# A change to a kernel

A Trainium2 kernel in raw Bass. Each change is traced through the code before it is run; then its result is given, and at the end why.

## The inputs

From the reference program:

~~~python
kernel_name = 'mk_gnn_resnorm_d4_gnn_r8_66adf8'
~~~

The reference program's inputs, by name, type and shape:

~~~text
x: float32 [6250, 64]
src: int32 [206250]
dst: int32 [206250]
edge_attr_16: float32 [206250, 16]
edge_attr_64: float32 [206250, 64]
edge_weight: float32 [206250]
L0_gnn_emb_ea: float32 [16, 64]
L0_gnn_Wl0: float32 [64, 64]
L0_gnn_bl0: float32 [64]
L0_gnn_Wr0: float32 [64, 64]
L0_gnn_Wl1: float32 [64, 64]
L0_gnn_bl1: float32 [64]
L0_gnn_Wr1: float32 [64, 64]
L0_gnn_Wl2: float32 [64, 64]
L0_gnn_bl2: float32 [64]
L0_gnn_Wr2: float32 [64, 64]
L1_gnn_W1_0: float32 [64, 64]
L1_gnn_W2_0: float32 [64, 64]
L1_gnn_W1_1: float32 [64, 64]
L1_gnn_W2_1: float32 [64, 64]
L3_gnn_W1: float32 [64, 64]
L3_gnn_as1: float32 [8, 8]
L3_gnn_ad1: float32 [8, 8]
L3_gnn_b1: float32 [64]
L3_gnn_W2: float32 [64, 64]
L3_gnn_as2: float32 [8, 8]
L3_gnn_ad2: float32 [8, 8]
L3_gnn_b2: float32 [64]
L3_gnn_W3: float32 [64, 64]
L3_gnn_as3: float32 [8, 8]
L3_gnn_ad3: float32 [8, 8]
L3_gnn_b3: float32 [64]
~~~

## The kernel

This version passes the check below. Parts that the changes do not touch are left out, as marked.

~~~python
import itertools
import numpy as np
import concourse.bass as bass
from concourse import mybir
from concourse.alu_op_type import AluOpType as ALU
from contextlib import ExitStack
F32 = mybir.dt.float32
B16 = mybir.dt.bfloat16
I32 = mybir.dt.int32
ACT = mybir.ActivationFunctionType
AX = mybir.AxisListType.X
N, E, D, EA, H, C = 6250, 206250, 64, 16, 8, 8
P = 128
G = 7
GE = G * P
NG = -(-E // GE)
# ... lines 17 to 19 left out
NP = NCH * CH
TC = CH // P
# ... lines 22 to 24 left out
R = 3
RR = 6
# ... lines 27 to 32 left out
TS = NP // P
GB = 4
SL = 112
MW = 120
NBK = 46
PC = 4
NPC = TS // PC
# ... lines 40 to 48 left out
GC = 13
NGC = TS // GC
# ... lines 51 to 54 left out
def ds(start, size):
    return bass.ds(start, size)
# ... lines 57 to 60 left out
        self.handle, self.base = handle, 0
    def at(self, count):
        return self.base + count
    def done(self, total):
        self.base += total
def due(count):
    return not isinstance(count, int) or count > 0
class Chain:
    def __init__(self, engine, sem):
        self.engine, self.sem, self.n, self.offset, self.per = engine, sem, 0, 0, 0
    def __call__(self, ins):
        self.n += 1
        ins.then_inc(self.sem.handle, 1)
        self.engine.wait_ge(self.sem.handle, self.sem.at(self.offset + self.n))
    def mark(self, ins):
        self.n += 1
        ins.then_inc(self.sem.handle, 1)
    def join(self):
        self.engine.wait_ge(self.sem.handle, self.sem.at(self.offset + self.n))
# ... lines 80 to 82 left out
def build(nc, A, out):
    ctx = ExitStack()
    with ctx:
        def sb(name, shape, dt=F32):
            return ctx.enter_context(nc.sbuf_tensor(name, shape, dt))
        def sem(name):
            return Sem(ctx.enter_context(nc.semaphore(name)))
        def dram(name, shape):
            return nc.dram_tensor(name, shape, F32, kind="Internal").ap()
        node_table = dram("node_table", (NP, D))
# ... lines 93 to 98 stand in the diff
        X = sb("X", [P, NP // P, D])
        drel = sb("drel", [P, NG, G])
        wgt = sb("wgt", [P, NG, G])
# ... lines 102 to 106 left out
        bad16 = sb("bad16", [P, 1], B16)
        off1 = sb("off1", [P, GB * NBK])
        blockbase = sb("blockbase", [P, NBK])
# ... lines 110 to 116 left out
        ident16 = sb("ident16", [P, P], B16)
        earlier16 = sb("earlier16", [P, P], B16)
        ones16 = sb("ones16", [P, P], B16)
        part1 = sb("part1", [P, 1])
# ... lines 121 to 143 left out
        work = sb("work", [P, 3 * R * GE])
# ... lines 145 to 169 left out
        def lay(region, sizes):
            at, rings = 0, []
            for n, size in sizes:
                rings.append([region[:, at + i * size:at + (i + 1) * size] for i in range(n)])
                at += n * size
            assert at <= region.shape[1]
            return rings
# ... lines 177 to 183 stand in the diff
        rem, remb, ranks = rem3
        blocks = lay(work[:], [(NGC, GC * MW)])[0] + lay(xT[:], [(NGC, GC * MW)])[0]
        NBL = len(blocks)
        hot = sb("hot", [P, GB * G, TS], B16)
        totals = sb("totals", [P, TS])
        in_bins = sb("in_bins", [P, TS], B16)
# ... lines 190 to 197 left out
        both = spare_y[:, 0:GT * (TS + GT)].rearrange("p (j n) -> p j n", n=TS + GT)
        same, sooner = [spare_y[:, GT * (TS + GT) + i * GT * GT // 2:GT * (TS + GT) + (i + 1) * GT * GT // 2].bitcast(B16
                        ).rearrange("p (j n) -> p j n", n=GT) for i in range(2)]
        fars = [[far[0], far[1]], [far[2], scratch[:, 0:GE]]]
        window8 = [extra[0:H, i * WIN:(i + 1) * WIN] for i in range(7)]
        apart = scratch[:, 2 * GE:]
        spread_outs = [apart[0:H, 2 * P * i:2 * P * (i + 1)].rearrange("h (v w) -> h v w", v=2) for i in range(2)]
        gat_rings = ([subcol[:], extra[:, 8 * WIN:8 * WIN + NSUB]],
                     [rep[:], scratch[:, GE:2 * GE].rearrange("p (j e) -> p j e", e=P)],
# ... lines 207 to 210 left out
                     [work[:, 2 * R * GE + 2 * i * P:2 * R * GE + 2 * (i + 1) * P] for i in range(RR)],
                     [work[:, 2 * R * GE + 2 * i * P:2 * R * GE + 2 * (i + 1) * P].bitcast(I32) for i in range(RR, RR + R)])
        scores = ctx.enter_context(nc.psum_tensor("scores", [P, 1024], F32))
        scores2 = ctx.enter_context(nc.psum_tensor("scores2", [P, 1024], F32))
        bank = {i: ctx.enter_context(nc.psum_tensor(f"bank{i}", [P, 512], F32)) for i in [4, 5, 6, 7]}
        bank[0], bank[1], bank[2], bank[3] = scores2[:, 0:512], scores2[:, 512:1024], scores[:, 0:512], scores[:, 512:1024]
        score_banks = [scores, scores2]
        s_load = sem("inputs_loaded")
        s_ve = sem("vector_chain")
        s_ac = sem("scalar_done")
        s_pe = sem("tensor_done")
        s_po = sem("pool_done")
        s_tab = sem("table_written")
# ... lines 224 to 230 stand in the diff
        s_attr64 = [sem(f"wide_attributes_loaded{i}") for i in range(R)]
        s_ids = [sem(f"sources_loaded{i}") for i in range(2)]
        s_blank = [sem(f"bins_blanked{i}") for i in range(2)]
# ... lines 234 to 242 stand in the diff
                 "pick_ready", "winmax_ready", "shift_ready", "colsT_ready", "avm_ready", "res_ready", "wide_ready",
                 "edge_ready", "z_done", "zpos_ready", "p_ready", "selT_ready",
                 "once", "prod_ready", "mean_ready", "cleared", "nodes_ready", "tile_ready", "x_ready", "act_ready", "kept",
                 "root_asked", "root_done", "scored", "gtile_ready", "back_ready", "taken", "scaled", "inverted", "count_ready"]
        q = {n: sem(n) for n in names}
        earlier = work[:, R * GE:R * GE + P]
        loads = [(ident[:], A["c_ident"]), (counts[:], A["c_counts"]), (earlier, A["c_earlier"]), (part[:], A["c_part"]), (part32[:], A["c_part32"]), (quad[:], A["c_quad"]), (subnode[:], A["c_subnode"]),
                 (pick[:], A["c_pick"]), (heads[:], A["c_heads"]), (widen[:], A["c_widen"]),
                 (denom[:], A["c_denom"]), (counted[:], A["c_counted"]), (blk[:], A["c_blk"]), (emb[:], A["emb"]), (wgt[:], A["wgt"]),
                 (X[:], A["x"].rearrange("(p t) d -> p t d", t=TS)),
# ... lines 253 to 257 left out
        group_dst = accT[0:PART, 0:PARTS * GE].bitcast(I32)
# ... lines 259 to 352 left out
        def slot_total(s, ring, n=NG):
            return n // ring + (s < n % ring)
        def turn(s, it):
            return it * (RR // R) + s // R
        token_vector_vector = sem("token_vector_to_vector")
        token_vector_scalar = sem("token_vector_to_scalar")
        token_scalar_vector = sem("token_scalar_to_vector")
        token_vector_tensor = sem("token_vector_to_tensor")
        token_tensor_vector = sem("token_tensor_to_vector")
        token_tensor_scalar = sem("token_tensor_to_scalar")
        token_scalar_tensor = sem("token_scalar_to_tensor")
        f_load, f_ea, f_scores, f_rep, f_done = [sem(f"further_{n}") for n in
# ... lines 365 to 372 left out
        def further(engine, group, window=None, closing=None, whole=0, opening=None):
# ... lines 374 to 405 left out
        def sum_further(name, table, attr, aux):
            n_load = 1 + attr + aux
            f_rows = sem(f"{name}_further_rows_loaded")
# ... lines 409 to 485 left out
        def gat_further(name):
            f_rows = sem(f"{name}_further_rows_loaded")
            with nc.Block() as block:
# ... lines 489 to 539 left out
                def _(ac):
# ... lines 541 to 546 left out
                    def window(g, k, start):
# ... lines 548 to 556 left out
                        nc.scalar.activation(avm[:], bank[6][0:WIN, 64:64 + 2 * H], ACT.Copy).then_inc(token_scalar_tensor.handle, 1)
# ... lines 558 to 631 left out
        def laps(per, u, it, j, ring):
            k = per * u + j
            return k % ring, it * (per * UB // ring) + k // ring
        def wait(engine, *pairs):
            some = [(s, c) for s, c in pairs if due(c)]
            for s, c in some:
                engine.wait_ge(s.handle, s.at(c))
            if some:
                engine.sem_inc(s_passed.handle, 1)
        def sage_pass(name, table, nodes, B, per, first_pass=False):
            g0, n1 = GB * B, NG - GB * B
# ... lines 643 to 649 stand in the diff
            add_at = 2 if first_pass else 4
            at_bin = [1, 4, 7, 10]
            at_aux = [2, 4, 6, 9, 11]
            assert len(at_plain) == per and n1 - per * B in (0, 1)
            spare = list(range(per * B, n1))
            pieces = NPC * B
            cellf = [c.rearrange("p (k w) -> p k w", w=PW) for c in cells]
            payf = [c.rearrange("p (k w) -> p k w", w=PW) for c in pays]
            lo16 = [c.bitcast(B16).rearrange("p (k w) -> p k w", w=2 * PW)[0:SL, :, 2 * D + 1:2 * D + 2] for c in pays]
            binf = [c.rearrange("p (j w) -> p j w", w=PW) for c in pay]
            spread, adj_sum = [bank[2], bank[1]], bank[4]
            joint = [bank[3]] if first_pass else [bank[3], bank[4]]
            sums = [bank[5]] if first_pass else [bank[5], bank[7]]
# ... lines 663 to 665 left out
            rank_sum = bank[0][:, G * D:G * D + TS]
            stored = bins[0:NBK * SL * TS, :].rearrange("(b p t) w -> b p (t w)", p=SL, t=TS)
            def acc_of(b, j):
                return (per + 1) * b + j
            def spot(b, u, it, i, n):
                return (*after(b, u, it, (i + n) // NPC), (i + n) % NPC)
            def binned_ahead(b):
                return first_pass and not (isinstance(b, int) and b + LEAD >= B)
            with nc.Block() as block:
                @block.sync
                def _(sp):
                    def plain_loads(b, u, it, j):
                        n = per * b + j
                        s, lap = laps(per, u, it, j, RR)
                        wait(sp, (s_rows[s], 16 * G * lap))
                        sp.dma_start(idx[s][:], A["src"][ds(n + g0, 1), :, :].rearrange("o p j -> (o p) j")
                                     ).then_inc(s_idx[s].handle, 16)
                        a, lap = laps(per, u, it, j, AR)
# ... lines 684 to 695 left out
                    def aux_load(b, u, it, j):
                        g = (GB + per) * b + j
                        s, lap = laps(GB + per, u, it, j, R)
# ... lines 699 to 707 stand in the diff
                                        source_load(*ahead[:2])
                                    if i in at_bin:
                                        bin_load(ahead[0], at_bin.index(i))
                                if i in at_aux:
                                    aux_load(b, u, it, at_aux.index(i))
                            if i in at_plain and not (isinstance(b, int) and b == B - 1):
                                plain_loads(*after(b, u, it, 1), at_plain.index(i))
                    if first_pass:
                        for b in range(LEAD):
# ... lines 717 to 722 stand in the diff
                    end = after(B - 1, (B - 1) % UB, (B - 1) // UB, 1)
                    for n in spare:
                        plain_loads(*end, 0)
                    if first_pass:
                        aux_load(*end, 0)
                @block.gpsimd
                def _(po):
# ... lines 730 to 737 left out
                    def half(u, b):
                        return 16 * (b // 2 + 1) if isinstance(b, int) else 8 * (b - u % 2) + 16
                    def gather(b, u, it, j):
                        n = per * b + j
                        s, lap = laps(per, u, it, j, RR)
                        wait(po, (s_idx[s], 16 * lap + 16), (q["rows_free"], n - RR + 1))
# ... lines 744 to 752 left out
                    if first_pass:
# ... lines 754 to 756 left out
                    for n in spare:
                        gather(*after(B - 1, (B - 1) % UB, (B - 1) // UB, 1), 0)
                @block.tensor
# ... lines 760 to 771 stand in the diff
                                                    nodes[:, i * PC + c, :], start=True, stop=True)
                        last.then_inc(q["fetched"].handle, 1)
                    def adjacency(b, u, i):
                        qn, k = NPC * b + i, NPC * u + i
                        wait(pe, (q["weighed"], qn + 1), (q["far_hot_ready"], qn + 1), (q["adj_out_ready"], qn))
                        for c in range(PC):
                            last = nc.tensor.matmul(adj_sum[:, c * MW:(c + 1) * MW], turned[k % R][0:SL, c * P:(c + 1) * P],
                                                    far_hot[k % RR][0:SL, c * MW:(c + 1) * MW], start=True, stop=True)
                        last.then_inc(q["adj_ready"].handle, 1)
                    def add_cells(b, u, i):
                        qn, k = NPC * b + i, NPC * u + i
                        wait(pe, (q["cells_ready"], qn + 1), (q["far_hot_ready"], qn + 1),
                             *([(q["accumulated"], (per + 1) * (b - SR + 1))] if i == 0 else []))
                        for c in range(PC):
                            last = nc.tensor.matmul(sums[u % SR][0:width, 0:MW], cellf[k % RR][0:SL, c, 0:width],
                                                    far_hot[k % RR][0:SL, c * MW:(c + 1) * MW],
                                                    start=i == 0 and c == 0, stop=i == NPC - 1 and c == PC - 1)
                        last.then_inc(q["cells_summed"].handle, 1)
                    def spot_before(b, u, it, i):
                        return (b, u, i - 1) if i else (*after(b, u, it, -1)[:2], NPC - 1)
                    def plain_ea(b, u, it, j):
                        n = per * b + j
                        a, lap = laps(per, u, it, j, AR)
                        wait(pe, (s_attr[a], 16 * lap + 16), (q["rows_free"], n - len(ea_banks) + 1),
# ... lines 796 to 800 left out
                    def plain_sums(b, u, it, j):
                        n = per * b + j
                        s, lap = laps(per, u, it, j, RR)
# ... lines 804 to 813 left out
                    def plain_event(b, u, it, j):
                        plain_ea(b, u, it, j)
                        if not (first_pass or isinstance(b, int) and b == 0 and j == 0):
# ... lines 817 to 826 left out
                    def aux_event(b, u, it, j):
                        g = (GB + per) * b + j
                        s, lap = laps(GB + per, u, it, j, R)
                        wait(pe, (s_attr64[s], 16 * lap + 16), (q["auxsel_ready"], g + 1), (q["auxacc_done"], g))
# ... lines 831 to 833 left out
                                                    start=c == 0, stop=c == G - 1)
                        last.then_inc(q["aux_ready"].handle, 1)
                    def body(b, u, it):
# ... lines 837 to 845 stand in the diff
                                if i in at_aux:
                                    aux_event(b, u, it, at_aux.index(i))
                            if i in at_plain:
                                plain_event(b, u, it, at_plain.index(i))
                            if first_pass and i == at_sums:
                                plain_sums(b, u, it, 0)
                            begun = isinstance(b, int) and b == 0
                            if first_pass and not (begun and i < 2):
# ... lines 854 to 861 left out
                                    add_cells(*spot_before(b, u, it, k))
                    if first_pass:
# ... lines 864 to 871 stand in the diff
                        adjacency(B - 1, (B - 1) % UB, NPC - 1)
                    add_cells(B - 1, (B - 1) % UB, NPC - 1)
# ... lines 874 to 876 left out
                    if first_pass:
                        aux_event(*end, 0)
                    plain_sums(*((*end, 0) if spare else plain_before(*end, 0)))
                @block.vector
# ... lines 881 to 889 stand in the diff
                                                bc(payf[s][0:SL, :, D + 1], [SL, PC, MW], 2), ALU.is_equal).then_inc(q["far_hot_ready"].handle, 1)
                    def join(qn, k, s):
                        wait(ve, (q["fetched"], qn + 1), (q["cells_summed"], qn - RR + 1))
                        nc.vector.tensor_tensor(cellf[s][0:SL, :, 0:D], joint[k % JR][0:SL, 0:PC * D].rearrange("p (c d) -> p c d", d=D),
                                                payf[s][0:SL, :, 0:D], ALU.add).then_inc(q["joined"].handle, 1)
                    def turned_cells(qn, k, s):
                        wait(ve, (q["adj_ready"], qn - R + 1))
                        nc.vector.tensor_tensor(turned[k % R][0:SL, :].rearrange("p (c m) -> p c m", m=P), bc(counts[0:SL, 1:P + 1], [SL, PC, P], 1),
                                                bc(payf[s][0:SL, :, D], [SL, PC, P], 2), ALU.is_equal).then_inc(q["turned_ready"].handle, 1)
                    def add_block(b, u):
                        base = ve.value_load(first_i[0:1, ds(GB * b, 1)], min_val=0, max_val=N)
                        w = accT[0:width, ds(base, MW)]
                        wait(ve, (q["cells_summed"], NPC * (b + 1)), (q["accumulated"], (per + 1) * (b + 1) - 1))
                        nc.vector.tensor_tensor(w, w, sums[u % SR][0:width, 0:MW], ALU.add).then_inc(q["accumulated"].handle, 1)
                    def plain_add(b, u, it, j):
                        n = per * b + j
                        s, lap = laps(per, u, it, j, RR)
                        wait(ve, (q["sum_ready"], n - R + 1))
                        nc.vector.tensor_tensor(sel[s % R][:], bc(iota[:], [P, G, WIN], 1), bc(drel[:, ds(n + g0, 1), :].rearrange("p o j -> p (o j)"), [P, G, WIN], 2),
                                                ALU.is_equal).then_inc(q["sel_ready"].handle, 1)
                        wait(ve, (s_rows[s], 16 * G * (lap + 1)), (q["ea_ready"], n + 1))
                        nc.vector.tensor_tensor(msg[s % R][:, :, 0:D], rows[s][:, :, 0:D],
                                                ea_banks[(per * u + j) % len(ea_banks)][:, 0:G * D].rearrange("p (j d) -> p j d", d=D), ALU.add
                                                ).then_inc(q["rows_free"].handle, 1)
                    def plain_accumulate(b, u, it, j):
                        n = per * b + j
                        s, lap = laps(per, u, it, j, RR)
# ... lines 917 to 927 left out
                    def split(b, u):
                        link.offset = LINKS * b
                        wait(ve, (s_ids[u % 2], 16 * (b // 2 + 1) if isinstance(b, int) else 8 * (b - u % 2) + 16), (q["ranked"], b))
                        link(nc.vector.tensor_scalar(quot[:], ids[u % 2][:], 2521, None, ALU.mult))
                        link(nc.vector.tensor_scalar(quot[:], quot[:], 17, None, ALU.logical_shift_right))
                        nc.vector.scalar_tensor_tensor(rem[:, :], quot[:], -float(TS), ids[u % 2][:], ALU.mult, ALU.add).then_inc(q["ids_split"].handle, 1)
# ... lines 934 to 950 left out
                    def place(b, u):
                        link.offset = LINKS * b
                        wait(ve, (q["ranked"], b + 1), (q["pay_ready"], GB * b + 1), *[(s_binned[r], 16 * G * (b - 1)) for r in range(GB)])
                        link(nc.vector.tensor_tensor(both[:, :, 0:TS], bc(rank_sum, [P, GT, TS], 1), hot[:], ALU.mult))
                        link(nc.vector.tensor_reduce(ranks[:, :], both, AX, ALU.add))
                        nc.vector.scalar_tensor_tensor(slots[u % 2][:], ranks[:, :], float(TS), remb[:, :], ALU.mult, ALU.add
# ... lines 957 to 959 left out
                    def aux_event(b, u, it, j):
                        g, k = (GB + per) * b + j, (GB + per) * u + j
                        wait(ve, (q["aux_ready"], g - 1))
                        nc.vector.tensor_tensor(aux_sel[k % 2][:], bc(iota[:], [P, G, WIN], 1), bc(drel[:, ds(g, 1), :].rearrange("p o j -> p (o j)"), [P, G, WIN], 2),
                                                ALU.is_equal).then_inc(q["auxsel_ready"].handle, 1)
# ... lines 965 to 969 left out
                    def body(b, u, it):
                        ahead = after(b, u, it, LEAD)
                        for i in range(NPC):
                            qn, k = NPC * b + i, NPC * u + i
                            s, lap = laps(NPC, u, it, i, RR)
# ... lines 975 to 982 stand in the diff
                                if i == at_bin[0] + 1:
                                    place(*ahead[:2])
                            if first_pass and i + 1 in at_aux:
                                aux_event(b, u, it, at_aux.index(i + 1))
                            if first_pass and i - 1 in at_aux:
# ... lines 988 to 990 left out
                            if first_pass and i == at_sums + 1:
                                plain_accumulate(b, u, it, 0)
# ... lines 993 to 1004 stand in the diff
                        plain_event(*end, 0)
                    if not spare:
                        plain_accumulate(*after(*end, -1), per - 1)
                    add_block(B - 1, (B - 1) % UB)
                    if first_pass:
# ... lines 1010 to 1014 left out
                def _(ac):
                    def blank(b, u):
                        wait(ac, (s_blank[u % 2], 16 * (b // 2) if isinstance(b, int) else 8 * (b - u % 2)))
                        width8 = TS * PW // 8
                        ac.dma_start(stored[ds(b, 1), :, :].rearrange("o p (c f) -> (o p) c f", c=8),
                                     bc(zeros[0:SL, 0:width8], [SL, 8, width8], 1)).then_inc(s_blank[u % 2].handle, 16)
                    def weigh(qn, k, s):
                        wait(ac, (q["turned_ready"], qn + 1))
                        for c in range(PC):
                            w = turned[k % R][0:SL, c * P:(c + 1) * P]
                            last = nc.scalar.activation(w, w, ACT.Copy, scale=payf[s][0:SL, c, D + 2:D + 3])
                        last.then_inc(q["weighed"].handle, 1)
                    def cells_load(b, u, it, i):
                        qn = NPC * b + i
                        s, lap = laps(NPC, u, it, i, RR)
                        if first_pass and i == 0:
                            wait(ac, *[(s_binned[r], 16 * G * (b + 1)) for r in range(GB)])
                        wait(ac, (q["weighed" if first_pass else "joined"], qn - RR + 1))
                        ac.dma_start(pays[s][0:SL, :], stored[ds(b, 1), :, i * PC * PW:(i + 1) * PC * PW].rearrange("o p f -> (o p) f")
                                     ).then_inc(s_pays[s].handle, 16)
                    def rectify(qn, s):
                        wait(ac, (q["joined"], qn + 1))
                        nc.scalar.activation(cellf[s][0:SL, :, 0:D], cellf[s][0:SL, :, 0:D], ACT.Relu).then_inc(q["cells_ready"].handle, 1)
                    def keep(b, u, it, i):
                        qn = NPC * b + i
                        s, lap = laps(NPC, u, it, i, R)
                        wait(ac, (q["adj_ready"], qn + 1), (s_kept[s], 16 * lap))
# ... lines 1042 to 1047 stand in the diff
                        nc.scalar.activation(binf[r][:, :, 0:D], bank[0][:, 0:G * D].rearrange("p (j d) -> p j d", d=D), ACT.Copy)
                        nc.scalar.activation(binf[r][:, :, D:PW], meta[u % 2][:, r * G:(r + 1) * G, :], ACT.Copy).then_inc(q["pay_ready"].handle, 1)
                    def plain_event(b, u, it, j):
                        n = per * b + j
                        s, lap = laps(per, u, it, j, RR)
                        wait(ac, (q["rows_free"], n + 1))
                        nc.scalar.activation(msg[s % R][:, :, 0:D], msg[s % R][:, :, 0:D], ACT.Relu).then_inc(q["msg_ready"].handle, 1)
                    def body(b, u, it):
                        ahead = after(b, u, it, LEAD)
                        if first_pass and not (isinstance(b, int) and b + LEAD + 1 >= B):
                            blank(b + LEAD + 1, u + LEAD + 1)
                        for i in range(NPC):
                            qn, k = NPC * b + i, NPC * u + i
                            s, lap = laps(NPC, u, it, i, RR)
                            if first_pass and i in at_bin and binned_ahead(b):
                                pack(ahead[0], ahead[1], at_bin.index(i))
                            if i in at_plain:
                                plain_event(b, u, it, at_plain.index(i))
                            rectify(qn, s)
                            if first_pass:
                                weigh(qn, k, s)
                                if i > 1:
# ... lines 1070 to 1075 stand in the diff
                        for b in range(LEAD + 1):
                            blank(b, b)
                        for b in range(LEAD):
                            for r in range(GB):
# ... lines 1080 to 1085 stand in the diff
                        keep(*after(*end, -1), NPC - 2)
                        keep(*after(*end, -1), NPC - 1)
                    for n in spare:
                        plain_event(*end, 0)
# ... lines 1090 to 1102 stand in the diff
            q["accumulated"].done(n1 + B)
# ... lines 1104 to 1109 stand in the diff
        def overflow():
            with nc.Block() as block:
                @block.vector
                def _(ve):
                    link = Chain(ve, s_ve)
                    link(nc.vector.tensor_reduce(bad[:, 0:1], maxrank[:], AX, ALU.max))
                    nc.vector.tensor_scalar(bad16[:], bad[:, 0:1], float(SL), None, ALU.is_ge).then_inc(q["bad_counted"].handle, 1)
# ... lines 1117 to 1126 left out
        def gin_pass(name, table, nodes):
            B, g0 = NBK, GB * NBK
# ... lines 1129 to 1131 left out
            with nc.Block() as block:
                @block.sync
                def _(sp):
                    def load(n, s, lap):
                        wait(sp, (s_rows[s], 16 * G * lap))
# ... lines 1137 to 1141 left out
                def _(po):
                    def gather(n, s, lap):
                        wait(po, (s_idx[s], 16 * lap + 16), (q["msg_ready"], n - RR + 1))
# ... lines 1145 to 1151 left out
                def _(ac):
                    def load(b, u, it):
                        for i in range(NGC):
                            s, lap = laps(NGC, u, it, i, NBL)
                            wait(ac, (q["cells_summed"], NGC * b + i - NBL + 1))
                            ac.dma_start(blocks[s], adj[ds(b, 1), :, i * GC * MW:(i + 1) * GC * MW].rearrange("o p f -> (o p) f")
                                         ).then_inc(s_block[s].handle, 16)
                    over_blocks(load, B)(ac.Fori)
                @block.tensor
                def _(pe):
# ... lines 1162 to 1168 left out
                    def body(b, u, it):
                        for i in range(NGC):
                            s, lap = laps(NGC, u, it, i, NBL)
                            wait(pe, (s_block[s], 16 * lap + 16), *([(q["accumulated"], 2 * (b - 1))] if i == 0 else []))
# ... lines 1173 to 1175 left out
                            last.then_inc(q["cells_summed"].handle, 1)
# ... lines 1177 to 1182 left out
                def _(ve):
                    ready_further(ve)
                    def plain_add(n, s, lap):
                        wait(ve, (q["sum_ready"], n - R + 1))
                        nc.vector.tensor_tensor(sel[s % R][:], bc(iota[:], [P, G, WIN], 1), bc(drel[:, ds(n + g0, 1), :].rearrange("p o j -> p (o j)"), [P, G, WIN], 2),
                                                ALU.is_equal).then_inc(q["sel_ready"].handle, 1)
                        wait(ve, (s_rows[s], 16 * G * (lap + 1)))
# ... lines 1190 to 1197 left out
                    def add_block(b, u):
                        base = ve.value_load(first_i[0:1, ds(GB * b, 1)], min_val=0, max_val=N)
                        w = accT[0:D, ds(base, MW)]
                        wait(ve, (q["cells_summed"], NGC * (b + 1)), (q["accumulated"], 2 * b + 1))
# ... lines 1202 to 1222 left out
        def chunks(fori, body, link=None, peeled=1):
# ... lines 1224 to 1233 left out
            if link is not None:
                assert link.close() == link.per
                link.sem.total = link.per * NCH
# ... lines 1237 to 1290 left out
        def sage_dense(i):
            last_one = i == 2
            with nc.Block() as block:
# ... lines 1294 to 1356 left out
                def _(ac):
                    if i == 0:
                        nc.scalar.activation(auxT[0:1, :], accT[D:D + 1, :], ACT.Copy).then_inc(q["kept"].handle, 1)
                        ac.wait_ge(q["kept"].handle, q["kept"].at(1))
                        for c in range(NCH):
                            ac.wait_ge(q["back_ready"].handle, q["back_ready"].at(c + 1))
                            nc.scalar.activation(chunk(accT, HI, c), flat(turns_out[c % 2][HI, :]), ACT.Copy).then_inc(q["kept"].handle, 1)
# ... lines 1364 to 1456 left out
        def gin_dense1():
            with nc.Block() as block:
# ... lines 1459 to 1518 left out
                def _(ac):
                    def back(c):
# ... lines 1521 to 1523 left out
                        nc.scalar.activation(xbuf[:], bank[3][LO, :], ACT.Copy).then_inc(q["x_ready"].handle, 1)
# ... lines 1525 to 1546 left out
        def gat_dense(k, nxt):
            bias = col["gb" + k]
            with nc.Block() as block:
# ... lines 1550 to 1626 left out
                def _(sp):
                    if nxt:
                        attend_sp(sp)
                    else:
                        whole = N // TS
                        rows_of = out[0:whole * TS, :].rearrange("(p t) d -> p t d", t=TS)
                        def body(c, left=0):
                            sp.wait_ge(q["tile_ready"].handle, q["tile_ready"].at(c + 1))
                            sp.sem_inc(s_passed.handle, 1)
                            if left:
                                row = whole * TS + c * TC
                                sp.dma_start(out[row:row + left, :].rearrange("(o t) d -> o t d", o=1), tbuf[whole:whole + 1, 0:left, :]).then_inc(s_out.handle, 16)
# ... lines 1639 to 1650 left out
        def gat_pass(name):
# ... lines 1652 to 1670 left out
            with nc.Block() as block:
                @block.sync
                def _(sp):
                    def ask(g, s, it):
                        lap = rounds(s, it, RR)
# ... lines 1676 to 1681 left out
                    def body(g, s, it):
# ... lines 1683 to 1688 left out
                        sp.dma_start(bufA[s % R][:].bitcast(I32), A["dst_rows"][ds(g, 1), :].broadcast_to([P, GE])
                                     ).then_inc(s_bA[s % R].handle, 16)
                        for h, n in enumerate(QUADS):
                            tiles_of = A["dst_rows"][ds(g, 1), h * QUAD * P:(h * QUAD + n) * P].rearrange("o (j e) -> (o j) e", e=P)
                            sp.dma_start(quads[s % R][0:n * WIN, h * P:(h + 1) * P], bc(tiles_of, [n, WIN, P], 1)
                                         ).then_inc(s_bA[s % R].handle, 16)
# ... lines 1695 to 1764 left out
                def _(ac):
# ... lines 1766 to 1779 left out
                    def distances(g, s, it):
                        ac.wait_ge(s_bA[s % R].handle, s_bA[s % R].at(rounds(s, it, R) * BLOADS + BLOADS))
# ... lines 1782 to 1805 left out
                def _(ve):
# ... lines 1807 to 1841 left out
                    def chosen(g, s, it):
# ... lines 1843 to 1845 left out
                        nc.vector.tensor_tensor(sel[s % R][:], bc(iota[:], [P, G, WIN], 1),
                                                bc(drel[:, ds(g, 1), :].rearrange("p o j -> p (o j)"), [P, G, WIN], 2),
                                                ALU.is_equal).then_inc(q["sel_ready"].handle, 1)
# ... lines 1849 to 1855 left out
                    def turned_choice(g, s, it):
                        ve.wait_ge(s_bA[s % R].handle, s_bA[s % R].at(rounds(s, it, R) * BLOADS + BLOADS))
# ... lines 1858 to 1860 left out
                        nc.vector.tensor_scalar(choice[s % RR], quads[s % R], first[:, ds(g, 1)], part32[:], ALU.subtract, ALU.is_equal).then_inc(q["selT_ready"].handle, 1)
# ... lines 1862 to 2017 left out
~~~

## The check

Each version is built for the chip and then run in the instruction-level simulator with its race detector on. The run must end, and the outputs must be finite and agree with the reference within bounds. A version can fail by a data race, a semaphore race, a deadlock, NaN or inf, wrong values, a read of memory that it has not written, or a refusal by the build. The simulator fills memory that was never written with NaN and refuses most reads of bytes that still belong to an earlier tile. The race detector takes semaphore waits and drains, with what follows from them, as order. Queue order serves between TensorE's matmuls and transposes, except in the row-tile case below; on another engine it does not order a compute instruction's write after an earlier compute instruction's read, whatever the distance. It also counts as data races, when nothing orders them, two engines on one PSUM bank and 32-partition quadrant, reads included; two matmuls from different row tiles of one tiling mode into one bank and quadrant; and two Pool instructions in which different Q7 cores both read or both write the same 16 partitions, the cores being counted from each operand's start partition. A wait on an engine's compute instruction covers its earlier compute instructions. Most reads of SBUF or PSUM bytes last written under another tensor's name are refused, padding included.

## Change 1, to the kernel above

~~~diff
--- before.py
+++ after.py
@@ -93,6 +93,7 @@
         gat_table = dram("gat_table", (NP, ROW))
         bins = dram("bins", ((NBK * SL + GB * GE) * TS, PW))
         adj = dram("adj", (NBK, P, TS * MW))
+        sources = dram("sources", (NBK, TS * SL // 2))
         accT = sb("accT", [P, NP])
         auxT = sb("auxT", [P, NP])
         xT = sb("xT", [P, NP])
@@ -177,7 +178,8 @@
         far_hot, cells, pays = lay(xT[:], [(RR, PC * MW), (RR, PC * PW), (RR, PC * PW)])
         near, turned, adj_out, attr64, attr_first, attr_bin = lay(work[:], [
             (R, PC * SL), (R, PC * P), (R, PC * MW), (R, G * D), (R, P), (GB, P)])
-        attr_later = lay(work[:], [(R, PC * SL), (RR, P)])[1]
+        kept_row = [work[0:1, (3 * R - 1) * GE + i * PC * SL // 2:(3 * R - 1) * GE + (i + 1) * PC * SL // 2] for i in range(R)]
+        attr_later, row = lay(work[:], [(R, PC * SL), (RR, P), (RR, PC * SL // 2)])[1:]
         pay, aux_sel, meta, rem3 = lay(scratch[:], [(GB, G * PW), (2, G * WIN), (2, GB * G * (PW - D)), (3, GB * G)])
         aux_sel = [x.rearrange("p (j w) -> p j w", w=WIN) for x in aux_sel]
         meta = [x.rearrange("p (j w) -> p j w", w=PW - D) for x in meta]
@@ -224,7 +226,8 @@
         s_out = sem("output_written")
         s_passed = sem("waits_passed")
         s_idx = [sem(f"idx_loaded{i}") for i in range(RR)]
-        s_bA = [sem(f"bufA_loaded{i}") for i in range(R)]
+        s_bA = [sem(f"bufA_loaded_or_row_kept{i}") for i in range(R)]
+        s_row_kept = s_bA
         s_rows = [sem(f"rows_loaded{i}") for i in range(GR)]
         s_attr = [sem(f"attributes_loaded{i}") for i in range(RR)]
         s_attr_bin = [sem(f"binned_attributes_loaded{i}") for i in range(GB)]
@@ -234,9 +237,10 @@
         s_binned = [sem(f"edges_binned{i}") for i in range(GB)]
         s_pays = [sem(f"cells_loaded{i}") for i in range(RR)]
         s_kept = [sem(f"adjacency_kept{i}") for i in range(R)]
-        s_block = [sem(f"block_loaded{i}") for i in range(2 * NGC)]
+        s_block = [sem(f"stored_piece_loaded{i}") for i in range(2 * NGC)]
+        s_row = s_block[0:RR]
         names = ["bad_counted", "bad_summed", "ids_split", "bins_hot", "bins_counted", "meta_ready", "ranked", "slot_ready", "bin_ea_ready", "pay_ready",
-                 "spread", "near_ready", "fetched", "joined", "cells_ready", "far_hot_ready", "weighed", "turned_ready", "adj_ready",
+                 "spread", "row_out_ready", "near_ready", "fetched", "joined", "cells_ready", "far_hot_ready", "weighed", "turned_ready", "adj_ready",
                  "adj_out_ready", "cells_summed", "accumulated", "auxsel_ready",
                  "rows_free", "ea_ready", "sum_ready", "aux_ready", "sel_ready", "pre_ready", "msg_ready", "acc_done",
                  "auxacc_done", "rep_ready", "scores_ready", "cols_ready", "far_ready", "max_done",
@@ -643,7 +647,7 @@
             width = D + 1 if first_pass else D
             attr_ring = attr_first if first_pass else attr_later
             AR = len(attr_ring)
-            ea_banks = [bank[0]]
+            ea_banks = [bank[0]] if first_pass else [bank[0], bank[1]]
             at_plain = [5] if first_pass else [1, 5, 9]
             at_sums = 8
             flush = [0, 3, 7, 12] if first_pass else [3, 7, 12]
@@ -699,9 +703,17 @@
                         wait(sp, (q["aux_ready"], g - R + 1))
                         sp.dma_start(attr64[s], A["attr64"][ds(g, 1), :, :].rearrange("o p f -> (o p) f")
                                      ).then_inc(s_attr64[s].handle, 16)
+                    def row_load(b, u, it, i):
+                        qn = NPC * b + i
+                        s, lap = laps(NPC, u, it, i, RR)
+                        wait(sp, (q["near_ready"], qn - RR + 1))
+                        sp.dma_start(row[s], sources[ds(b, 1), i * PC * SL // 2:(i + 1) * PC * SL // 2].broadcast_to([P, PC * SL // 2])
+                                     ).then_inc(s_row[s].handle, 16)
                     def body(b, u, it):
                         ahead = after(b, u, it, LEAD)
                         for i in range(NPC):
+                            if not first_pass and not (isinstance(b, int) and NPC * b + i + RR >= pieces):
+                                row_load(*spot(b, u, it, i, RR))
                             if first_pass:
                                 if binned_ahead(b):
                                     if i == 0:
@@ -717,6 +729,9 @@
                             source_load(b, b)
                             for r in range(GB):
                                 bin_load(b, r)
+                    else:
+                        for i in range(RR):
+                            row_load(0, 0, 0, i)
                     for j in range(per):
                         plain_loads(0, 0, 0, j)
                     over_blocks(body, B)(sp.Fori)
@@ -760,12 +775,13 @@
                 def _(pe):
                     def spread_cells(qn, b, u, it, i):
                         s, lap = laps(NPC, u, it, i, RR)
-                        wait(pe, (s_pays[s], 16 * lap + 16), (q["near_ready"], qn - 1))
+                        wait(pe, (s_pays[s], 16 * lap + 16), (q["near_ready"], qn - 1), (q["row_out_ready"], qn - 1))
                         for c in range(PC):
                             last = nc.tensor.matmul(spread[(NPC * u + i) % 2][:, c * SL:(c + 1) * SL], lo16[s][:, c, :].broadcast_to([SL, P]),
                                                     ident16[0:SL, 0:SL], start=True, stop=True)
                         last.then_inc(q["spread"].handle, 1)
-                    def fetch(qn, k, i):
+                    def fetch(qn, b, u, it, i):
+                        k = NPC * u + i
                         wait(pe, (q["near_ready"], qn + 1), (q["joined"], qn - JR + 1))
                         for c in range(PC):
                             last = nc.tensor.matmul(joint[k % JR][0:SL, c * D:(c + 1) * D], near[k % R][:, c * SL:(c + 1) * SL],
@@ -837,9 +853,9 @@
                         ahead = after(b, u, it, LEAD)
                         for i in range(NPC):
                             qn, k = NPC * b + i, NPC * u + i
-                            if not (isinstance(b, int) and qn + 2 >= pieces):
+                            if first_pass and not (isinstance(b, int) and qn + 2 >= pieces):
                                 spread_cells(qn + 2, *spot(b, u, it, i, 2))
-                            fetch(qn, k, i)
+                            fetch(qn, b, u, it, i)
                             if first_pass:
                                 if i in at_bin and binned_ahead(b):
                                     bin_event(ahead[0], ahead[1], at_bin.index(i))
@@ -864,8 +880,8 @@
                         for b in range(LEAD):
                             for r in range(GB):
                                 bin_event(b, b, r)
-                    spread_cells(0, 0, 0, 0, 0)
-                    spread_cells(1, 0, 0, 0, 1)
+                        spread_cells(0, 0, 0, 0, 0)
+                        spread_cells(1, 0, 0, 0, 1)
                     over_blocks(body, B)(pe.Fori)
                     if first_pass:
                         adjacency(B - 1, (B - 1) % UB, NPC - 2)
@@ -881,9 +897,12 @@
                 def _(ve):
                     link = Chain(ve, s_ve)
                     ready_further(ve)
-                    def near_cells(qn, k):
-                        wait(ve, (q["spread"], qn + 1), (q["fetched"], qn - R + 1))
-                        nc.vector.tensor_scalar(near[k % R], spread[k % 2][:, 0:PC * SL], part1[:], None, ALU.is_equal).then_inc(q["near_ready"].handle, 1)
+                    def near_cells(qn, b, u, it, i):
+                        k = NPC * u + i
+                        s, lap = laps(NPC, u, it, i, RR)
+                        wait(ve, (q["spread"], qn + 1) if first_pass else (s_row[s], 16 * lap + 16), (q["fetched"], qn - R + 1))
+                        found = spread[k % 2][:, 0:PC * SL] if first_pass else row[s].bitcast(B16)
+                        nc.vector.tensor_scalar(near[k % R], found, part1[:], None, ALU.is_equal).then_inc(q["near_ready"].handle, 1)
                     def far_cells(qn, s, lap):
                         wait(ve, (s_pays[s], 16 * lap + 16), (q["cells_summed"], qn - RR + 1), *([(q["adj_ready"], qn - RR + 1)] if first_pass else []))
                         nc.vector.tensor_tensor(far_hot[s][0:SL, :].rearrange("p (c m) -> p c m", m=MW), bc(counts[0:SL, 1:MW + 1], [SL, PC, MW], 1),
@@ -975,8 +994,8 @@
                             if i == add_at and not (isinstance(b, int) and b == 0):
                                 add_block(*after(b, u, it, -1)[:2])
                             far_cells(qn, s, lap)
-                            if not (isinstance(b, int) and qn == pieces - 1):
-                                near_cells(qn + 1, k + 1)
+                            if first_pass and not (isinstance(b, int) and qn == pieces - 1):
+                                near_cells(qn + 1, *spot(b, u, it, i, 1))
                             if first_pass and binned_ahead(b):
                                 if i == 0:
                                     split(*ahead[:2])
@@ -993,12 +1012,16 @@
                             join(qn, k, s)
                             if first_pass:
                                 turned_cells(qn, k, s)
+                            elif not (isinstance(b, int) and qn + 2 >= pieces):
+                                near_cells(qn + 2, *spot(b, u, it, i, 2))
                     if first_pass:
                         nc.vector.tensor_tensor(sooner, bc(counts[:, 0:GT], [P, GT, GT], 1), bc(counts[:, 0:GT], [P, GT, GT], 2), ALU.is_lt)
                         for b in range(LEAD):
                             split(b, b)
                             place(b, b)
-                    near_cells(0, 0)
+                    near_cells(0, 0, 0, 0, 0)
+                    if not first_pass:
+                        near_cells(1, 0, 0, 0, 1)
                     over_blocks(body, B)(ve.Fori)
                     end = after(B - 1, (B - 1) % UB, (B - 1) // UB, 1)
                     for n in spare:
@@ -1042,6 +1065,13 @@
                         nc.scalar.activation(adj_out[s], adj_sum[:, 0:PC * MW], ACT.Copy).then_inc(q["adj_out_ready"].handle, 1)
                         wait(ac, (q["adj_out_ready"], qn + 1))
                         ac.dma_start(adj[ds(b, 1), :, i * PC * MW:(i + 1) * PC * MW].rearrange("o p f -> (o p) f"), adj_out[s]).then_inc(s_kept[s].handle, 16)
+                    def keep_row(b, u, it, i):
+                        qn, k = NPC * b + i, NPC * u + i
+                        s, lap = laps(NPC, u, it, i, R)
+                        wait(ac, (q["near_ready"], qn + 1), (s_row_kept[s], 16 * lap))
+                        nc.scalar.activation(kept_row[s].bitcast(B16), spread[k % 2][0:1, 0:PC * SL], ACT.Copy).then_inc(q["row_out_ready"].handle, 1)
+                        wait(ac, (q["row_out_ready"], qn + 1))
+                        ac.dma_start(sources[ds(b, 1), i * PC * SL // 2:(i + 1) * PC * SL // 2], kept_row[s]).then_inc(s_row_kept[s].handle, 16)
                     def pack(b, u, r):
                         m = GB * b + r
                         wait(ac, (q["bin_ea_ready"], m + 1), (s_binned[r], 16 * G * b), (q["meta_ready"], b + 1))
@@ -1070,6 +1100,8 @@
                                     keep(b, u, it, i - 2)
                                 elif not (isinstance(b, int) and b == 0):
                                     keep(*after(b, u, it, -1), NPC + i - 2)
+                                if not (isinstance(b, int) and qn == pieces - 1):
+                                    keep_row(*spot(b, u, it, i, 1))
                             if not (isinstance(b, int) and qn + RR >= pieces):
                                 cells_load(*spot(b, u, it, i, RR))
                     if first_pass:
@@ -1080,6 +1112,8 @@
                                 pack(b, b, r)
                     for i in range(RR):
                         cells_load(0, 0, 0, i)
+                    if first_pass:
+                        keep_row(0, 0, 0, 0)
                     over_blocks(body, B)(ac.Fori)
                     end = after(B - 1, (B - 1) % UB, (B - 1) // UB, 1)
                     if first_pass:
@@ -1090,13 +1124,16 @@
                     if first_pass:
                         for i in range(R):
                             ac.wait_ge(s_kept[i].handle, s_kept[i].at(16 * slot_total(i, R, pieces)))
+                            ac.wait_ge(s_row_kept[i].handle, s_row_kept[i].at(16 * slot_total(i, R, pieces)))
             for s in range(RR):
                 s_idx[s].done(16 * slot_total(s, RR, n1))
                 s_rows[s].done(16 * G * slot_total(s, RR, n1))
                 s_pays[s].done(16 * slot_total(s, RR, pieces))
+                if not first_pass:
+                    s_row[s].done(16 * slot_total(s, RR, pieces))
             for s in range(AR):
                 s_attr[s].done(16 * slot_total(s, AR, n1))
-            for x in ["spread", "near_ready", "fetched", "joined", "cells_ready", "far_hot_ready", "cells_summed"]:
+            for x in (["spread", "row_out_ready"] if first_pass else []) + ["near_ready", "fetched", "joined", "cells_ready", "far_hot_ready", "cells_summed"]:
                 q[x].done(pieces)
             for x in ["ea_ready", "rows_free", "sel_ready", "msg_ready", "sum_ready"]:
                 q[x].done(n1)
@@ -1104,6 +1141,7 @@
             if first_pass:
                 for s in range(R):
                     s_kept[s].done(16 * slot_total(s, R, pieces))
+                    s_row_kept[s].done(16 * slot_total(s, R, pieces))
                 s_ve.done((6 + 3 + 3) * B)
                 overflow()
             sum_further(name, table, True, first_pass)
~~~

### Trace

1. Hunks in order.
   - New DRAM tensor `sources`, (NBK, TS*SL//2).
   - `kept_row`: three views on partition 0 of `work`. `attr_later` is laid together with a new ring `row`, six slots.
   - `s_row_kept` is `s_bA`, and `s_row` is `s_block[0:RR]`. One new semaphore, `row_out_ready`.
   - `ea_banks` gains bank[1] in later passes.
   - Sync: `row_load` in later passes.
   - Tensor: `spread_cells` only in the first pass, with an added wait. `fetch` has new arguments.
   - Vector: `near_cells` reads PSUM in the first pass and `row` later, where it runs two pieces ahead.
   - Scalar: `keep_row` in the first pass, plus end waits.
   - `done` totals follow.

2. Sizes. PC=4, GC=13 and N=6250 point to TS=52, so NPC=13 and NGC=4. `sources` has 52*56 = 2912 columns. Piece i covers i*224 to i*224+224, and the last ends at 13*224 = 2912. NG = 231. With NBK=46 and per=1, n1=47, one spare, pieces=598. With per=3, 231-7B in (0,1) gives B=33, n1=99, pieces=429. The first pass fills 46 rows of `sources` and a later pass reads 33, so no unwritten row is read.

3. Space in `work`, 3*3*896 = 8064 columns. The first-pass layout adds 1344+1536+1440+1344+384+512 = 6560. `kept_row` starts at 8*896 = 7168 and ends at 7168+672 = 7840, so it is clear of that layout and inside the tensor. The later layout is near 0..1344, attr_later 1344..2112, row 2112..3456. Within the printed layouts nothing overlaps. The aliases in lines 145 to 169 are left out.

4. Value path. `spread` holds the bf16 half-word of column D, the same on every partition, in fp32. `activation(kept_row[s].bitcast(B16), spread[k % 2][0:1, 0:PC * SL], ACT.Copy)` writes 448 bf16 values into 224 words. They came from bf16, so nothing is rounded. The output is in SBUF, so the PSUM write-dtype rule is not involved. `row_load` broadcasts the 224 words to 128 partitions, and `row[s].bitcast(B16)` gives [P, 448], matching `near[k % R]`. The comparison sees the same numbers as before. Both SBUF operands start at partition 0. Is the order of cells kept? Column c*SL+w is written and read alike.

5. PSUM in the first pass. Scalar and Vector both read one spread bank in quadrant 0. The Trainium skill's PSUM page counts read against read from two engines as a collision. Can `near_cells(qn)` and `keep_row(qn)` meet? `keep_row` waits `(q["near_ready"], qn + 1)`, so Vector's read has finished, and the Tensor write before it follows through Vector's wait on `spread`. The next use of that bank is piece qn+2: `spread_cells` waits near_ready and row_out_ready at (qn+2)-1 = qn+1, so both readers of piece qn are finished. Vector's read of qn+2 follows that matmul. Parity: 13*6 = 78 pieces per unrolled trip is even if UB is 6, as the divisibility by RR suggests, so k%2 stays consistent. Ordered for pieces 0, 1, 2 and in the middle.

6. Does the new Tensor wait close a cycle? Tensor body qn opens with `spread_cells(qn+2)`, needing `keep_row(qn)`, which Scalar issues in body qn-1 after rectify(qn-1), weigh(qn-1) and keep(qn-3).
   - joined(qn) needs fetch(qn-1), in Tensor body qn-1, already issued.
   - near_ready(qn+1) needs spread of piece qn, in Tensor body qn-2.
   - turned_ready(qn) needs adj_ready(qn-3).
   - keep(qn-3) needs adjacency of piece qn-3, issued in Tensor body qn-1.
   - `pack` at i=1 needs bin_event of the same Tensor body, and metadata that Vector makes from `split` on. Even Vector's `place` at i=2 stands ahead of join(2), with near_cells(qn+1) fed by an earlier Tensor body.
   None needs Tensor body qn. Exact placement of the metadata is left out.

7. First trips: Tensor's `spread_cells(0)` and `(1)` ask row_out_ready >= -1 and 0, both dropped by `due`. In body 0, piece 2 asks for 1, supplied by the prologue's `keep_row(0, 0, 0, 0)`, which comes after the six `cells_load` calls that feed spread 0. Last trip: pieces 596 and 597 are kept from bodies 595 and 596; body 597 skips. The count is 598, equal to `done(pieces)`.

8. `kept_row` reuse: slot qn%3 is rewritten only after `(s_row_kept[s], 16 * lap)`. For piece 3, s=0, lap=1, value 16: the DMA of piece 0 has fully landed. The DMA starts after the wait on row_out_ready qn+1. At the end Scalar waits every slot's total, 200, 199 and 199 DMAs, so `sources` is in DRAM before the block closes. One DMA is in flight per semaphore.

9. Later pass, `row`. Prologue loads 0..5; body qn loads qn+6 after near_ready >= qn+1, the reader of that slot. Vector's wait is 16*lap+16: piece 6 has s=0, lap=1, value 32. The previous increment to 16 was waited before near_ready rose, so no two DMAs mix on a semaphore. Static last block: load for 428 is issued at 422, and 423 onward skip. Sync's `plain_loads` waits on gathers of two blocks earlier, which do not need the rows behind it.

10. `near` ring of three. After join(qn), Vector writes piece qn+2 into slot (qn+2)%3, last read by fetch(qn-1). Its wait is fetched >= (qn+2)-3+1 = qn, which covers fetch(qn-1). Prologue makes 0 and 1, body makes 2 to 428, total 429. fetch(qn) waits near_ready qn+1, made two bodies before: no cycle.

11. Removed `spread_cells` in later passes carried a wait on s_pays. Who else orders reads of `pays`? `far_cells(qn)` on Vector waits `(s_pays[s], 16 * lap + 16)` ahead of join(qn), and rectify and add_cells follow join. The refill waits `joined`. Covered. q["spread"] is neither incremented nor totalled there, consistent.

12. bank[1] in later passes: its spread user is gone. Two ea banks alternate by (per*u+j)%2. Tensor waits rows_free >= n-1, so ea n-2 is read. 18 groups per unrolled trip is even. Tensor's index is in left-out lines; the wait already uses `len(ea_banks)`. joint uses 3 and 4, sums 5 and 7.

13. Shared semaphores: `s_row` takes six of eight. Bases advance by 16*slot_total for both `s_row` and `s_row_kept`. The printed gin and gat waits use `.at`, so the shifts carry over. Only one hardware semaphore is added; the total cannot be formed.

14. Weighing: the riskiest new access is Scalar's read of the spread bank beside Vector and Tensor, closed by near_ready qn+1 on one side and row_out_ready qn-1 on the other. The left-out aliases of `work` and the semaphore count remain small doubts. The forecast is that the version runs clean and agrees with the reference.

Verdict before the run: it passes the check (chance of passing: 84 in 100).

### Result

The version passed the check. It also gave the right result on a Trainium2 chip.

## Why change 1 passed

A near version failed with a data race:

~~~text
PsumBankConflict: PSUM bank conflict (core 0): DVE READ(scores) and the earlier Activation READ(scores) both use PSUM bank 0, partitions 0-31, and nothing orders them: the earlier instruction is Activation instruction #26 and engine DVE is only synchronized with Activation instructions through #17.
Prior Instruction I-19265 : ACT Activation out=[dt.bfloat16@work_set+14336:[[16128, 1], [1, 448]]] in=[dt.float32@scores_set:[[1024, 1], [1, 448]], 0, 1, 0] func=ActivationFunctionType.Copy  update:S[row_out_ready]++1
[cut]
~~~

From that version to this one:

~~~diff
--- before.py
+++ after.py
@@ -1069,5 +1069,5 @@
                         qn, k = NPC * b + i, NPC * u + i
                         s, lap = laps(NPC, u, it, i, R)
-                        wait(ac, (q["spread"], qn + 1), (s_row_kept[s], 16 * lap))
+                        wait(ac, (q["near_ready"], qn + 1), (s_row_kept[s], 16 * lap))
                         nc.scalar.activation(kept_row[s].bitcast(B16), spread[k % 2][0:1, 0:PC * SL], ACT.Copy).then_inc(q["row_out_ready"].handle, 1)
                         wait(ac, (q["row_out_ready"], qn + 1))
@@ -1090,6 +1090,4 @@
                             qn, k = NPC * b + i, NPC * u + i
                             s, lap = laps(NPC, u, it, i, RR)
-                            if first_pass and not (isinstance(b, int) and qn == pieces - 1):
-                                keep_row(*spot(b, u, it, i, 1))
                             if first_pass and i in at_bin and binned_ahead(b):
                                 pack(ahead[0], ahead[1], at_bin.index(i))
@@ -1103,4 +1101,6 @@
                                 elif not (isinstance(b, int) and b == 0):
                                     keep(*after(b, u, it, -1), NPC + i - 2)
+                                if not (isinstance(b, int) and qn == pieces - 1):
+                                    keep_row(*spot(b, u, it, i, 1))
                             if not (isinstance(b, int) and qn + RR >= pieces):
                                 cells_load(*spot(b, u, it, i, RR))
~~~

The weak place is the first pass's spread bank. Tensor writes it, and two engines now read it: Vector in `near_cells` and Scalar in the new `keep_row`. The deciding rule is that two engines on one PSUM bank and quadrant with no order between them conflict, reads included. The check, the message and the Trainium skill's PSUM page all say so.

The line that keeps it right is `wait(ac, (q["near_ready"], qn + 1), (s_row_kept[s], 16 * lap))`: Scalar reads a piece only after Vector has read it. The next matmul into that bank, piece qn+2, waits for near_ready and row_out_ready at qn+1, so it follows both reads.

The near version waited on `(q["spread"], qn + 1)`, the same increment that releases Vector, so the two reads were unordered. Its message names this pair: DVE READ(scores) against an Activation that updates `row_out_ready`. The input starts at scores column 0, which is `bank[2]`, `spread[0]`. The output, 14336 bf16 elements into `work`, is column 7168, `kept_row[0]`. An even k with slot 0 fits piece 0, likely the prologue call.

That version also had `keep_row` earlier in Scalar's body. The new wait supplies the order. What the move alone does was not run.

The trace in hindsight. Step 5 decided it: it asked whether Vector's and Scalar's reads of one spread bank can meet, and closed this with `(q["near_ready"], qn + 1)` and the two Tensor waits at qn+1. The near version's run confirms that this was the real risk. Steps 5 and 12 guess that UB is 6. Step 6 rests on left-out lines for the metadata and for where the adjacency matmuls stand, step 12 on the left-out bank index, and steps 3 and 13 on unseen aliases of `work` and an unformed semaphore total. The pass settles these doubts for the simulator and the build. The stated chip run gave the right result.

To carry over. When a change gives a PSUM bank and quadrant a second reader on another engine, check that one reader waits for the other's completion, not merely for the matmul that releases both, and that the next write waits for both.
